# LayerNorm, causal linear attention and FP8-rounded feed-forward layer with residuals

A Trainium2 kernel in raw Bass, and a series of changes to it. Each change is traced through the code, then its result is given.

The kernel walks 64 tiles of 128 tokens, and each of the five queues runs its own unrolled loop over the tiles, with only semaphore counts to order one queue against another. The tensor engine makes transposes, projections, key-value updates and output products in a ring of four PSUM tensors `R`, where `take` waits for the reader of the take four places earlier, while `S` holds scores and attention outputs. `sm` is the left operand of `values`: masked scores from the vector engine in one half of its rows and queries from the scalar engine in the other. `v1` is the right operand, a ring of five slots with value rows, a ones column for the denominator, and the running `state` or `mid` copied in by `spread`. The gpsimd queue applies the norms and sets up the constants, and the sync queue moves data, including the DMA transposes.

## The inputs

The reference program's inputs, by name, type and shape:

~~~text
L0_attn_x: float32 [8, 1024, 512]
L0_attn_W_attn: float32 [512, 1536]
L0_attn_b_attn: float32 [1536]
L0_attn_W_proj: float32 [512, 512]
L0_attn_b_proj: float32 [512]
L0_ffn_weight: float32 [512, 512]
L0_ffn_bias: float32 [512]
~~~

## The kernel

This version passes the check below.

~~~python
from contextlib import ExitStack
import concourse.bass as bass
from concourse import mybir
ALU = mybir.AluOpType
ACT = mybir.ActivationFunctionType
AX = mybir.AxisListType
F32 = mybir.dt.float32
F16 = mybir.dt.float16
BF16 = mybir.dt.bfloat16
F8 = mybir.dt.float8e4
I32 = mybir.dt.int32
D = 512
B = 8
T = 1024
P = 128
HALF = P // 2
W = 33
NT = B * T // P
NB = NT // 4
PER = T // P
LN_EPS = 1e-5
DEN_EPS = 1e-6
NX = 14
NR = 4
NV = 5
ORDER = (0, 4, 1, 5, 2, 6, 3, 7, 8, 9, 10, 11)
ORDER_0 = (0, 1, 2, 3, 4, 5, 6, 7, 8, 9, 10, 11)
FEATURES = (0, 4, 1, 5, 2, 6, 3, 7)
FEATURES_0 = (0, 1, 2, 3, 4, 5, 6, 7)
XB_ORDER = (*(m for n in range(8) for m in (n + 8, n)), *range(16, NT))
def qkv_count(j, i):
    return 12 * j + (ORDER if j else ORDER_0).index(i) + 1
def phi_count(j, i):
    return 8 * j + (FEATURES if j else FEATURES_0).index(i) + 1
def xb_count(m):
    return XB_ORDER.index(m) + 1
def tail(n):
    return n >= NT - 4
def chunks(n):
    j, c = divmod(n, 4)
    if n < NT - 5:
        return [(j + 1, 3 * c), (j + 1, 3 * c + 1)], [(j + 1, 3 * c + 2)]
    return [(NB - 1, 9 + n - (NT - 5))] if n < NT - 2 else [], []
class Engine:
    def __init__(self, e):
        self.e = e
        self.seen = {}
    def wait_ge(self, sem, value):
        if self.seen.get(sem.name, 0) < value:
            self.e.wait_ge(sem, value)
            self.seen[sem.name] = value
def build(nc, x_d, wa_d, ba_d, wp_d, bp_d, wf_d, bf_d, out_d):
    ctx = ExitStack()
    with ctx:
        def sb(name, shape, dt):
            return ctx.enter_context(nc.sbuf_tensor(name, shape, dt))
        def psum(name):
            return ctx.enter_context(nc.psum_tensor(name, [P, 512], F32))
        def sem(name):
            return ctx.enter_context(nc.semaphore(f"s_{name}"))
        xs = sb("xs", [P, NX, D], F32)
        xn = sb("xn", [P, 2, D], F32)
        xnhl = sb("xnhl", [P, 4, 2, D], F16)
        xt = [sb(f"xt{i}", [P, 8, D], F16) for i in range(2)]
        qk = [sb(f"qk{i}", [P, 8, D], F32) for i in range(2)]
        v1 = sb("v1", [P, NV, 2, 16, W], F32)
        ktok = sb("ktok", [P, 2, D], F32)
        rel = sb("rel", [P, 2, D], F32)
        state = sb("state", [P, 2, 4 * W], F32)
        mid = sb("mid", [P, 4 * W], F32)
        den = sb("den", [P, 16], F32)
        y = sb("y", [P, D], F32)
        yhl = sb("yhl", [P, 2, 2, D], F16)
        yt = sb("yt", [P, 2, 8, P], F16)
        x2 = sb("x2", [P, 2, D], F32)
        x28 = sb("x28", [P, D], F8)
        x2b = sb("x2b", [P, 2, D], BF16)
        x2t = sb("x2t", [P, 2, 4, P], BF16)
        o16 = sb("o16", [P, 2, D], F16)
        wh = sb("wh", [P, 4, 3 * D], F16)
        wl = sb("wl", [P, 4, 3 * D], F16)
        wph = sb("wph", [P, 4, D], F16)
        wpl = sb("wpl", [P, 4, D], F16)
        wft = sb("wft", [P, 4, D], BF16)
        raw = sb("raw", [P, 3, 4, D], F32)
        causal = sb("causal", [P, HALF], F32)
        ident = sb("ident", [P, P], F32)
        bqk = sb("bqk", [P, 8], F32)
        bv = sb("bv", [P, D], F32)
        bp = sb("bp", [P, D], F32)
        bf = sb("bf", [P, D], F32)
        half = sb("half", [P, 1], F32)
        st1 = sb("st1", [P, 4, 12], F32)
        st2 = sb("st2", [P, 4, 12], F32)
        wm = sb("wm", [P, 36], F32)
        R = [psum(f"R{i}") for i in range(NR)]
        S = ctx.enter_context(nc.psum_tensor("S", [P, 4, D], F32))
        Y = S[:, :, 4 * HALF:4 * HALF + 4 * W]
        UN = [wm[:, 7 * i + 4:7 * i + 5] for i in range(4)]
        UP = [wm[:, 7 * i + 5:7 * i + 6] for i in range(4)]
        UN_V, UN_P = wm[:, 33:34], wm[:, 34:35]
        raw_p = xs[:, NX - 4:NX, :]
        w_f = raw[:, 0, :, :]
        w_8 = raw[:, 1, 0:2, :].rearrange("p a n -> p (a n)").bitcast(F8).rearrange("p (i k n) -> p i k n", i=2, k=4)
        w_lo, w_hi = w_8[:, 0, :, :], w_8[:, 1, :, :]
        sm = raw[:, 2, :, :].rearrange("p h (a m) -> p h a m", a=2)
        w_b = raw[:, 1, 2:4, :].rearrange("p a n -> p (a n)").bitcast(BF16).rearrange("p (k n) -> p k n", k=4)
        s_x = [sem(f"xi{i}") for i in range(NX)]
        s_out = [sem(f"xo{i}") for i in range(NX)]
        s_wa = [sem(f"wa{i}") for i in range(3)]
        s_wf, s_wp, s_bqk, s_bva, s_bias = sem("wf"), sem("wp"), sem("bqk"), sem("bva"), sem("bias")
        s_wft = sem("wft")
        s_xt = [sem(f"xt{t}") for t in range(4)]
        s_yt = [sem(f"yt{i}") for i in range(2)]
        s_x2t = [sem(f"x2t{i}") for i in range(2)]
        s_t1, s_qkv, s_score, s_ktr, s_delta = sem("t1"), sem("qkv"), sem("score"), sem("ktr"), sem("delta")
        s_av, s_ty, s_proj, s_ffn, s_t2, s_most = sem("av"), sem("ty"), sem("proj"), sem("ffn"), sem("t2"), sem("most")
        s_xth, s_size, s_wh, s_relu, s_whi = sem("xth"), sem("size"), sem("wh"), sem("relu"), sem("whi")
        s_xhi, s_ktok, s_q, s_wph, s_spread = sem("xhi"), sem("ktok"), sem("q"), sem("wph"), sem("spread")
        s_x28, s_x2b, s_yh, s_yth, s_o16 = sem("x28"), sem("x2b"), sem("yh"), sem("yth"), sem("o16")
        s_bn1, s_var1, s_bn2, s_var2 = sem("bn1"), sem("var1"), sem("bn2"), sem("var2")
        s_peak, s_all, s_range, s_up = sem("peak"), sem("all"), sem("range"), sem("up")
        s_xtl, s_wl, s_wfd, s_phi, s_vs, s_bv = sem("xtl"), sem("wl"), sem("wfd"), sem("phi"), sem("vs"), sem("bv")
        s_xlo, s_v, s_wpl, s_smd = sem("xlo"), sem("v"), sem("wpl"), sem("smd")
        s_mid, s_state, s_den, s_dinv, s_y, s_ytl = sem("mid"), sem("state"), sem("den"), sem("dinv"), sem("y"), sem("ytl")
        s_x1, s_res = sem("x1"), sem("res")
        s_ident, s_causal, s_half, s_wfc = sem("ident"), sem("causal"), sem("half"), sem("wfc")
        s_rs1, s_xn, s_rs2, s_x2, s_xb, s_x1b = sem("rs1"), sem("xn"), sem("rs2"), sem("x2"), sem("xb"), sem("x1b")
        s_yl, s_blank, s_one = sem("yl"), sem("blank"), sem("one")
        bank = {}
        def four(t):
            return t.rearrange("p (g m) -> p g m", g=4)
        def heads(t):
            return t.rearrange("p (h i) -> p h i", h=16)
        def scored(a):
            rows = half_rows(a)
            return S[rows, :, 0:4 * HALF].rearrange("p h (g t) -> p h g t", g=4)
        def causal_over(a):
            return causal[half_rows(a), :].unsqueeze(1).unsqueeze(1).broadcast_to([HALF, 4, 4, HALF])
        def parts(n):
            j, c = divmod(n, 4)
            return qk[j % 2], v1[:, n % NV, :, :, :], j, c
        def half_rows(a):
            return slice(a * HALF, (a + 1) * HALF)
        def tokens(n, a):
            c = n % 4
            return slice(c * P + a * HALF, c * P + (a + 1) * HALF), half_rows(a)
        block = ctx.enter_context(nc.Block())
        @block.tensor
        def _(e):
            pe = Engine(e)
            ring = {"n": 0, "free": [None] * NR}
            def take(key, freed, value):
                r = ring["n"] % NR
                ring["n"] += 1
                if ring["free"][r]:
                    pe.wait_ge(*ring["free"][r])
                ring["free"][r] = (freed, value)
                bank[key] = R[r]
                return R[r]
            def matmul(out, a, b, start, stop):
                return e.matmul(out, a, b, start=start, stop=stop, skip_group_check=True)
            def transposes(out, ins):
                for i, a in enumerate(ins):
                    last = e.transpose(out[:, i * P:(i + 1) * P], a, ident[:, :])
                return last
            def t1(m):
                out = take(("t1", m), s_xtl, m + 1)
                pe.wait_ge(s_ident, 2)
                pe.wait_ge(s_xn, m + 1)
                transposes(out, [xn[:, m % 2, k * P:(k + 1) * P] for k in range(4)]).then_inc(s_t1, 1)
            def most(i):
                out = take(("most", i), s_all, i + 1)
                pe.wait_ge(s_ident, 2)
                if i == 2:
                    pe.wait_ge(s_peak, 1)
                else:
                    pe.wait_ge(s_size, min(i, 2) + 1)
                matmul(out[:, 0:P], wm[:, 7 * i:7 * i + 1].broadcast_to([P, P]), ident[:, :], True, True).then_inc(s_most, 1)
            def proj_qkv(j, i):
                t = i - 8
                xh, xl = xt[j % 2][:, 0:4, :], xt[j % 2][:, 4:8, :]
                if i < 8:
                    out = take(("qkv", j, i), s_relu, phi_count(j, i))
                    for t in range(4):
                        if j:
                            pe.wait_ge(s_xt[t], 16 * j)
                    cols = slice(i * P, (i + 1) * P)
                    if i or j:
                        pe.wait_ge(s_wl, i // 2 + 1)
                        mms = [(a[:, k, cols], b[:, k, :]) for k in range(4) for a, b in ((wh, xh), (wh, xl), (wl, xh))]
                    else:
                        pe.wait_ge(s_wh, 1)
                        pe.wait_ge(s_xth, 4)
                        mms = [(a[:, k, cols], b[:, k, :]) for a, b in ((wh, xh), (wh, xl), (wl, xh)) for k in range(4)]
                else:
                    out = take(("qkv", j, i), s_v, 4 * j + t + 1)
                    if j:
                        pe.wait_ge(s_xt[t], 16 * j)
                    pe.wait_ge(s_wl, 6)
                    cols = slice(t * P, (t + 1) * P)
                    mms = [(a[:, k, cols], b[:, k, 2 * D:]) for k in range(4)
                           for a, b in ((xh, wh), (xh, wl), (xl, wh))]
                for m, (a, b) in enumerate(mms):
                    if i == j == 0 and m == 4:
                        pe.wait_ge(s_xtl, 4)
                    if i == j == 0 and m == 8:
                        pe.wait_ge(s_wl, 1)
                    mm = matmul(out[:, :], a, b, m == 0, m == 11)
                mm.then_inc(s_qkv, 1)
            def k_tokens(n):
                src, v, j, c = parts(n)
                cols = slice(c * P, (c + 1) * P)
                out = take(("ktok", n), s_ktok, n + 1)
                for g in range(4):
                    pe.wait_ge(s_phi, phi_count(j, 4 + g))
                transposes(out, [src[:, 4 + g, cols] for g in range(4)]).then_inc(s_ktr, 1)
            def update(n):
                src, v, j, c = parts(n)
                passes = n % PER < PER - 1
                out = [take(("delta", n, 0), s_mid, n + 1)]
                if passes:
                    out.append(take(("delta", n, 1), s_state, n + 2))
                pe.wait_ge(s_ktok, n + 1)
                pe.wait_ge(s_v, n + 1)
                for g in range(4):
                    for a in range(len(out)):
                        rows = tokens(n, a)[1]
                        for h in range(4):
                            at = 4 * g + h
                            mm = matmul(out[a][32 * h:32 * h + 32, g * W:(g + 1) * W],
                                        ktok[rows, n % 2, 32 * at:32 * at + 32], v[rows, a, at, :], True, True)
                mm.then_inc(s_delta, 1)
            def scores(n):
                src, v, j, c = parts(n)
                if n:
                    pe.wait_ge(s_y, n)
                for g in range(4):
                    pe.wait_ge(s_phi, phi_count(j, g))
                    pe.wait_ge(s_phi, phi_count(j, 4 + g))
                    for a in range(2):
                        cols, out = tokens(n, a)
                        for h in range(4):
                            rows = slice(32 * h, 32 * h + 32)
                            mm = matmul(S[out, h, g * HALF:(g + 1) * HALF], src[rows, 4 + g, cols], src[rows, g, cols],
                                        True, True)
                mm.then_inc(s_score, 1)
            def values(n):
                src, v, j, c = parts(n)
                pe.wait_ge(s_smd, n + 1)
                pe.wait_ge(s_q, n + 1)
                pe.wait_ge(s_v, n + 1)
                pe.wait_ge(s_spread, n + 1)
                for g in range(4):
                    for h in range(4):
                        for a in range(2):
                            mm = matmul(Y[half_rows(a), h, g * W:(g + 1) * W], sm[:, h, a, g * HALF:(g + 1) * HALF],
                                        v[:, a, 4 * g + h, :], True, True)
                mm.then_inc(s_av, 1)
            def t_y(n):
                out = take(("ty", n), s_ytl, n - NT + 5)
                pe.wait_ge(s_y, n + 1)
                transposes(out, [y[:, h * P:(h + 1) * P] for h in range(4)]).then_inc(s_ty, 1)
            def proj(n):
                out = take(("proj", n), s_x1, n + 1)
                pe.wait_ge(s_wpl, 1)
                if tail(n):
                    pe.wait_ge(s_yth, n - NT + 5)
                    pe.wait_ge(s_ytl, n - NT + 5)
                else:
                    pe.wait_ge(s_yt[n % 2], 16 * (n // 2 + 1))
                mms = [(a + h, b, h) for a, b in ((0, wph), (0, wpl), (4, wph)) for h in range(4)]
                for i, (k, b, h) in enumerate(mms):
                    mm = matmul(out[:, :], yt[:, n % 2, k, :], b[:, h, :], i == 0, i == 11)
                mm.then_inc(s_proj, 1)
            def t2(n):
                if n >= NT - 2:
                    out = take(("t2", n), s_x28, n + 1)
                    pe.wait_ge(s_x2, n + 1)
                    transposes(out, [x2[:, n % 2, k * P:(k + 1) * P] for k in range(4)]).then_inc(s_t2, 1)
            def ffn(n):
                out = take(("ffn", n), s_o16, n + 1)
                pe.wait_ge(s_wft, 64)
                if n >= NT - 2:
                    pe.wait_ge(s_x2b, n + 1)
                else:
                    pe.wait_ge(s_x2t[n % 2], 16 * (n // 2 + 1))
                for k in range(4):
                    mm = matmul(out[:, :], x2t[:, n % 2, k, :], wft[:, k, :], k == 0, k == 3)
                mm.then_inc(s_ffn, 1)
            def ahead(made):
                for j, s in made:
                    proj_qkv(j, ORDER[s])
            for m in range(4):
                t1(m)
            most(0)
            for i in range(12):
                proj_qkv(0, i)
                if i in (0, 2, 11):
                    most((0, 2, 11).index(i) + 1)
                if i == 9:
                    k_tokens(0)
            update(0)
            for n in range(NT + 2):
                j, c = divmod(n, 4)
                if n < NT:
                    scores(n)
                    ahead(chunks(n)[0])
                    if tail(n - 1):
                        t_y(n - 1)
                    if n + 1 < NT:
                        k_tokens(n + 1)
                    if n:
                        ahead(chunks(n)[1])
                    values(n)
                    if n + 1 < NT:
                        update(n + 1)
                    if n == 0:
                        ahead(chunks(n)[1])
                if 1 <= n <= NT:
                    proj(n - 1)
                if n == NT - 1:
                    t_y(n)
                if n >= 2:
                    t2(n - 2)
                    ffn(n - 2)
        @block.scalar
        def _(e):
            act = Engine(e)
            def copy(out, in_, **more):
                return e.activation(out, in_, ACT.Copy, **more)
            def phi(j, i):
                dst = qk[j % 2]
                u = phi_count(j, i) - 1
                act.wait_ge(s_qkv, qkv_count(j, i))
                act.wait_ge(s_bqk, 16)
                if j >= 2:
                    act.wait_ge(s_av, 4 * j - 4)
                e.activation(dst[:, i, :], bank["qkv", j, i][:, :], ACT.Exp, scale=UN[i // 4], bias=bqk[:, i:i + 1])
                if u >= 2:
                    act.wait_ge(s_phi, u - 1)
                e.activation(rel[:, u % 2, :], bank["qkv", j, i][:, :], ACT.Relu, scale=UN[i // 4],
                             bias=bqk[:, i:i + 1]).then_inc(s_relu, 1)
            def attn_size(i):
                cols = slice(i * D, (i + 1) * D)
                act.wait_ge(s_wa[i], 16)
                e.activation(wl[:, :, cols].bitcast(BF16), raw[:, i, :, :], ACT.Abs,
                             accum_out=wm[:, 7 * i:7 * i + 1]).then_inc(s_size, 1)
            def proj_size():
                act.wait_ge(s_wp, 64)
                e.activation(wpl[:, :, :].bitcast(BF16), raw_p, ACT.Abs, accum_out=wm[:, 21:22]).then_inc(s_size, 1)
            def attn_weight(i):
                cols = slice(i * 256, (i + 1) * 256)
                of = slice(i % 2 * 256, i % 2 * 256 + 256)
                act.wait_ge(s_up, i // 2 + 1)
                copy(wh[:, :, cols], raw[:, i // 2, :, of], scale=UP[i // 2]).then_inc(s_wh, 1)
            def proj_weight():
                act.wait_ge(s_up, 4)
                copy(wph[:, :, :], raw_p, scale=UP[3]).then_inc(s_wph, 1)
            def ffn_half():
                act.wait_ge(s_wl, 4)
                act.wait_ge(s_wfc, 4)
                copy(w_hi, w_f, scale=0.5, saturate=False).then_inc(s_whi, 1)
            def ln1_parts(m):
                act.wait_ge(s_xn, m + 1)
                if m >= 8:
                    act.wait_ge(s_xt[m % 4], 16 * (m // 4 - 1))
                copy(xnhl[:, m % 4, 0, :], xn[:, m % 2, :]).then_inc(s_xhi, 1)
            def k_tokens(n):
                act.wait_ge(s_ktr, n + 1)
                if n >= 2:
                    act.wait_ge(s_delta, n - 1)
                copy(ktok[:, n % 2, :], bank["ktok", n][:, :]).then_inc(s_ktok, 1)
            def queries(n):
                src, v, j, c = parts(n)
                for g in range(4):
                    act.wait_ge(s_phi, phi_count(j, g))
                act.wait_ge(s_wl, 6)
                if n:
                    act.wait_ge(s_av, n)
                for a in range(2):
                    for p in range(2):
                        q = src[half_rows(p), 0:4, tokens(n, a)[0]].unsqueeze(1).broadcast_to([HALF, 2, 4, HALF])
                        dst = sm[half_rows(1 - a), 2 * p:2 * p + 2, a, :].rearrange("p h (g t) -> p h g t", g=4)
                        made = copy(dst, q)
                made.then_inc(s_q, 1)
            def spread(n):
                v = v1[:, n % NV, :, :, :].rearrange("p a (g h) w -> p a g h w", g=4)
                act.wait_ge(s_one, 2)
                if n >= NV:
                    act.wait_ge(s_av, n - NV + 1)
                for a in range(2):
                    act.wait_ge(*((s_mid, n + 1) if a else (s_state, n + 1)))
                    held = mid if a else state[:, n % 2, :]
                    for h in range(4):
                        at, rows = HALF * (1 - a) + 32 * (h % 2), slice(32 * h, 32 * h + 32)
                        made = copy(v[at:at + 32, a, :, h, :], held[rows, :].rearrange("p (g w) -> p g w", g=4))
                made.then_inc(s_spread, 1)
            def t2(n):
                i = n % 2
                if n >= NT - 2:
                    act.wait_ge(s_t2, n - NT + 3)
                    act.wait_ge(s_x2b, n)
                    copy(x28[:, :], bank["t2", n][:, :], saturate=False).then_inc(s_x28, 1)
                    act.wait_ge(s_x28, n + 1)
                    act.wait_ge(s_ffn, n - 1)
                    copy(x2t[:, i, :, :], four(x28[:, :])).then_inc(s_x2b, 1)
                    return
                act.wait_ge(s_x2, n + 1)
                if n:
                    act.wait_ge(s_x2b, n)
                copy(x28[:, :], x2[:, i, :], saturate=False).then_inc(s_x28, 1)
                act.wait_ge(s_x28, n + 1)
                if n >= 2:
                    act.wait_ge(s_x2t[i], 16 * (n // 2))
                copy(x2b[:, i, :], x28[:, :]).then_inc(s_x2b, 1)
            def values(n):
                if not tail(n):
                    act.wait_ge(s_y, n + 1)
                    if n >= 2:
                        act.wait_ge(s_yt[n % 2], 16 * (n // 2))
                    copy(yhl[:, n % 2, 0, :], y[:, :]).then_inc(s_yh, 1)
            def t_y(n):
                act.wait_ge(s_ty, n - NT + 5)
                act.wait_ge(s_proj, n - 1)
                copy(yt[:, n % 2, 0:4, :], four(bank["ty", n][:, :])).then_inc(s_yth, 1)
            def ffn(n):
                act.wait_ge(s_ffn, n + 1)
                if n >= 2:
                    act.wait_ge(s_res, n - 1)
                copy(o16[:, n % 2, :], bank["ffn", n][:, :]).then_inc(s_o16, 1)
            def ahead(made):
                for j, s in made:
                    if s < 8:
                        phi(j, ORDER[s])
            def t1(m):
                act.wait_ge(s_t1, m + 1)
                copy(xt[0][:, 0:4, m * P:(m + 1) * P], four(bank["t1", m][:, :])).then_inc(s_xth, 1)
            t1(0)
            t1(1)
            t1(2)
            attn_size(0)
            t1(3)
            attn_weight(0)
            attn_weight(1)
            attn_size(1)
            phi(0, 0)
            attn_weight(2)
            attn_weight(3)
            phi(0, 1)
            ln1_parts(4)
            phi(0, 2)
            ln1_parts(5)
            phi(0, 3)
            attn_weight(4)
            phi(0, 4)
            attn_weight(5)
            phi(0, 5)
            ln1_parts(6)
            phi(0, 6)
            ln1_parts(7)
            phi(0, 7)
            queries(0)
            k_tokens(0)
            proj_size()
            ffn_half()
            for n in range(NT + 2):
                j, c = divmod(n, 4)
                if n < NT:
                    if n == 0:
                        spread(n)
                        proj_weight()
                    if n >= 2:
                        t2(n - 2)
                    if n:
                        queries(n)
                    ahead(chunks(n)[0][:1])
                    if n:
                        spread(n)
                    if n + 8 < NT:
                        ln1_parts(n + 8)
                    ahead(chunks(n)[0][1:])
                    if tail(n - 1):
                        t_y(n - 1)
                    if n + 1 < NT:
                        k_tokens(n + 1)
                    if n:
                        ahead(chunks(n)[1])
                    values(n)
                    if n == 0:
                        ahead(chunks(n)[1])
                if n == NT - 1:
                    t_y(n)
                if n >= NT:
                    t2(n - 2)
                if n >= 2:
                    ffn(n - 2)
        @block.vector
        def _(e):
            dve = Engine(e)
            def stats(src, row, s_bn, s_var, n):
                e.bn_stats(row[:, 0:6], src).then_inc(s_bn, 1)
                dve.wait_ge(s_bn, 2 * n + 1)
                e.bn_aggr(row[:, 6:8], row[:, 0:6]).then_inc(s_bn, 1)
                dve.wait_ge(s_bn, 2 * n + 2)
                e.tensor_scalar(row[:, 8:9], row[:, 6:7], -1.0, None, ALU.mult)
                e.tensor_scalar(row[:, 9:10], row[:, 7:8], LN_EPS, None, ALU.add).then_inc(s_var, 1)
            def ln1(m):
                dve.wait_ge(s_x[m % NX], 16 * (m // NX + 1))
                if m >= 4:
                    dve.wait_ge(s_xn, m - 3)
                stats(xs[:, m % NX, :], st1[:, m % 4, :], s_bn1, s_var1, m)
            def phi(j, i):
                u = phi_count(j, i)
                dve.wait_ge(s_relu, u)
                e.scalar_tensor_tensor(qk[j % 2][:, i, :], qk[j % 2][:, i, :], 1.0, rel[:, (u - 1) % 2, :],
                                       ALU.min, ALU.add).then_inc(s_phi, 1)
            def v_out(j, t):
                dve.wait_ge(s_qkv, qkv_count(j, 8 + t))
                dve.wait_ge(s_bv, 1)
                n = 4 * j + t
                dve.wait_ge(s_one, 2)
                if n >= NV:
                    dve.wait_ge(s_av, n - NV + 1)
                for a in range(2):
                    rows = half_rows(a)
                    made = e.scalar_tensor_tensor(v1[rows, n % NV, a, :, 0:32], heads(bank["qkv", j, 8 + t][rows, :]),
                                                  UN_V[rows], heads(bv[rows, :]), ALU.mult, ALU.add)
                made.then_inc(s_v, 1)
            def scores(n):
                dve.wait_ge(s_score, n + 1)
                dve.wait_ge(s_causal, 3)
                if n:
                    dve.wait_ge(s_av, n)
                for a in range(2):
                    dst = sm[half_rows(a), :, a, :].rearrange("p h (g t) -> p h g t", g=4)
                    made = e.tensor_tensor(dst, scored(a), causal_over(a), ALU.mult)
                made.then_inc(s_smd, 1)
            def no_state():
                e.memset(state[:, 0, :], 0.0).then_inc(s_state, 1)
            def update(n):
                dve.wait_ge(s_delta, n + 1)
                dve.wait_ge(s_state, n + 1)
                dve.wait_ge(s_spread, n)
                e.tensor_tensor(mid[:, :], bank["delta", n, 0][:, 0:4 * W], state[:, n % 2, :], ALU.add).then_inc(s_mid, 1)
                if n % PER < PER - 1:
                    dve.wait_ge(s_mid, n + 1)
                    e.tensor_tensor(state[:, (n + 1) % 2, :], bank["delta", n, 1][:, 0:4 * W], mid[:, :],
                                    ALU.add).then_inc(s_state, 1)
                elif n + 1 < NT:
                    e.memset(state[:, (n + 1) % 2, :], 0.0).then_inc(s_state, 1)
            def values(n):
                out = Y.rearrange("p h (g w) -> p h g w", w=W)
                inv = den[:, :].rearrange("p (h g) -> p h g", h=4).unsqueeze(3)
                dve.wait_ge(s_av, n + 1)
                dve.wait_ge(s_y, n)
                e.tensor_scalar(inv, out[:, :, :, 32:33], DEN_EPS, None, ALU.add).then_inc(s_den, 1)
                dve.wait_ge(s_den, n + 1)
                e.reciprocal(den[:, :], den[:, :]).then_inc(s_dinv, 1)
                dve.wait_ge(s_dinv, n + 1)
                if tail(n - 1):
                    dve.wait_ge(s_ty, n - NT + 4)
                elif n:
                    dve.wait_ge(s_yl, n)
                    dve.wait_ge(s_yh, n)
                dst = y[:, :].rearrange("p (h g i) -> p h g i", h=4, g=4)
                e.tensor_tensor(dst, out[:, :, :, 0:32], inv.broadcast_to([P, 4, 4, 32]), ALU.mult).then_inc(s_y, 1)
            def t_y(n):
                dve.wait_ge(s_yth, n - NT + 5)
                e.tensor_tensor(yt[:, n % 2, 4:8, :], four(bank["ty", n][:, :]), yt[:, n % 2, 0:4, :],
                                ALU.subtract).then_inc(s_ytl, 1)
            def proj(n):
                x = xs[:, n % NX, :]
                dve.wait_ge(s_proj, n + 1)
                dve.wait_ge(s_xb, xb_count(n))
                e.scalar_tensor_tensor(x, bank["proj", n][:, :], UN_P, x, ALU.mult, ALU.add).then_inc(s_x1, 1)
                dve.wait_ge(s_x1, n + 1)
                if n >= 4:
                    dve.wait_ge(s_x2, n - 3)
                stats(x, st2[:, n % 4, :], s_bn2, s_var2, n)
            def ffn(n):
                x = xs[:, n % NX, :]
                dve.wait_ge(s_o16, n + 1)
                dve.wait_ge(s_x1b, n + 1)
                e.tensor_tensor(x, o16[:, n % 2, :], x, ALU.add).then_inc(s_res, 1)
            def ahead(made):
                for j, s in made:
                    if s < 8:
                        phi(j, ORDER[s])
                    else:
                        v_out(j, s - 8)
            def peak(src, dst, axes):
                return e.tensor_reduce(dst, src, axes, ALU.max, apply_absolute_value=True)
            def pow2(dst, src):
                return e.tensor_scalar(dst.bitcast(I32), src.bitcast(I32), 0x7F800000, None, ALU.bitwise_and)
            def scale(i):
                at = 7 * i
                dve.wait_ge(s_most, i + 1)
                e.tensor_reduce(wm[:, at + 1:at + 2], bank["most", i][:, 0:P], AX.X, ALU.max).then_inc(s_all, 1)
                dve.wait_ge(s_all, i + 1)
                e.tensor_scalar(wm[:, at + 2:at + 3], wm[:, at + 1:at + 2], 2.0 ** -80, 2.0 ** 80,
                                ALU.max, ALU.min).then_inc(s_range, 1)
                dve.wait_ge(s_range, 3 * i + 1)
                pow2(wm[:, at + 3:at + 4], wm[:, at + 2:at + 3]).then_inc(s_range, 1)
                dve.wait_ge(s_range, 3 * i + 2)
                e.tensor_scalar(wm[:, at + 4:at + 5], wm[:, at + 3:at + 4], 2.0 ** (-13 if i == 2 else -14), None,
                                ALU.mult).then_inc(s_range, 1)
                dve.wait_ge(s_range, 3 * i + 3)
                e.reciprocal(wm[:, at + 5:at + 6], wm[:, at + 4:at + 5]).then_inc(s_up, 1)
            def v_peak():
                dve.wait_ge(s_wa[2], 16)
                peak(raw[:, 2, :, :], wm[:, 14:15], AX.XY).then_inc(s_peak, 1)
            def t1_parts(m):
                cols = slice(m * P, (m + 1) * P)
                dve.wait_ge(s_xth, m + 1)
                e.tensor_tensor(xt[0][:, 4:8, cols], four(bank["t1", m][:, :]), xt[0][:, 0:4, cols],
                                ALU.subtract).then_inc(s_xtl, 1)
            def attn_weight(i):
                cols = slice(i * 256, (i + 1) * 256)
                of = slice(i % 2 * 256, i % 2 * 256 + 256)
                dve.wait_ge(s_wh, i + 1)
                e.scalar_tensor_tensor(wl[:, :, cols], raw[:, i // 2, :, of], UP[i // 2], wh[:, :, cols],
                                       ALU.mult, ALU.subtract).then_inc(s_wl, 1)
            def v_scale():
                dve.wait_ge(s_bva, 16)
                dve.wait_ge(s_up, 3)
                peak(bv[:, :], wm[:, 28:29], AX.X).then_inc(s_vs, 1)
                dve.wait_ge(s_vs, 1)
                e.scalar_tensor_tensor(wm[:, 29:30], wm[:, 17:18], 2.0 * D, wm[:, 28:29],
                                       ALU.mult, ALU.add).then_inc(s_vs, 1)
                dve.wait_ge(s_vs, 2)
                pow2(wm[:, 30:31], wm[:, 29:30]).then_inc(s_vs, 1)
                dve.wait_ge(s_vs, 3)
                e.tensor_scalar(wm[:, 31:32], wm[:, 30:31], 2.0 ** -14, None, ALU.mult).then_inc(s_vs, 1)
                dve.wait_ge(s_vs, 4)
                e.reciprocal(wm[:, 32:33], wm[:, 31:32]).then_inc(s_vs, 1)
                dve.wait_ge(s_vs, 5)
                e.tensor_tensor(UN_V, UN[2], wm[:, 32:33], ALU.mult)
                e.tensor_scalar(bv[:, :], bv[:, :], wm[:, 32:33], None, ALU.mult).then_inc(s_bv, 1)
            def proj_scale():
                scale(3)
                dve.wait_ge(s_up, 4)
                e.tensor_tensor(UN_P, UN[3], wm[:, 31:32], ALU.mult)
            def proj_weight():
                dve.wait_ge(s_wph, 1)
                e.scalar_tensor_tensor(wpl[:, :, :], raw_p, UP[3], wph[:, :, :],
                                       ALU.mult, ALU.subtract).then_inc(s_wpl, 1)
            def ffn_low():
                dve.wait_ge(s_wfc, 4)
                e.tensor_scalar(w_lo, w_f, 240.0, -240.0, ALU.min, ALU.max, saturate=False).then_inc(s_wfd, 1)
            def ffn_high():
                dve.wait_ge(s_whi, 1)
                dve.wait_ge(s_wfd, 1)
                e.scalar_tensor_tensor(w_hi, w_hi, 2.0, w_lo, ALU.mult, ALU.subtract, saturate=False).then_inc(s_wfd, 1)
            def ffn_round():
                dve.wait_ge(s_wfd, 2)
                e.tensor_scalar(w_hi, w_hi, 1.5 * 2.0 ** 23, -1.5 * 2.0 ** 23, ALU.add, ALU.add,
                                saturate=False).then_inc(s_wfd, 1)
            def ffn_sum():
                dve.wait_ge(s_wfd, 3)
                for f in range(4):
                    e.tensor_tensor(w_b[:, f, :], w_hi[:, f, :], w_lo[:, f, :], ALU.add).then_inc(s_wfd, 1)
            no_state()
            for m in range(4):
                ln1(m)
            t1_parts(0)
            t1_parts(1)
            t1_parts(2)
            scale(0)
            t1_parts(3)
            attn_weight(0)
            attn_weight(1)
            v_peak()
            scale(1)
            ln1(4)
            attn_weight(2)
            phi(0, 0)
            attn_weight(3)
            ln1(5)
            phi(0, 1)
            scale(2)
            phi(0, 2)
            ln1(6)
            attn_weight(4)
            phi(0, 3)
            ln1(7)
            attn_weight(5)
            phi(0, 4)
            v_scale()
            phi(0, 5)
            phi(0, 6)
            phi(0, 7)
            v_out(0, 0)
            v_out(0, 1)
            ffn_low()
            v_out(0, 2)
            v_out(0, 3)
            update(0)
            proj_scale()
            for n in range(NT + 2):
                j, c = divmod(n, 4)
                if n < NT:
                    if n + 8 < NT:
                        ln1(n + 8)
                    scores(n)
                    if n == 0:
                        ffn_high()
                    ahead(chunks(n)[0][:1])
                    ahead(chunks(n)[0][1:])
                    if tail(n - 1):
                        t_y(n - 1)
                    if n:
                        ahead(chunks(n)[1])
                    values(n)
                    if n + 1 < NT:
                        update(n + 1)
                    if n == 0:
                        ahead(chunks(n)[1])
                        proj_weight()
                        ffn_round()
                    if n == 1:
                        ffn_sum()
                if 1 <= n <= NT:
                    proj(n - 1)
                if n == NT - 1:
                    t_y(n)
                if n >= 2:
                    ffn(n - 2)
        @block.gpsimd
        def _(e):
            pool = Engine(e)
            def norm(dst, src, row, s_rs, s_done, n):
                e.tensor_tensor(row[:, 10:11], row[:, 9:10], half[:, :], ALU.pow).then_inc(s_rs, 1)
                pool.wait_ge(s_rs, n + 1)
                return e.tensor_scalar(dst, src, row[:, 8:9], row[:, 10:11], ALU.add, ALU.mult).then_inc(s_done, 1)
            def ln1(m):
                pool.wait_ge(s_var1, m + 1)
                pool.wait_ge(s_half, 1)
                if 2 <= m < 6:
                    pool.wait_ge(s_t1, m - 1)
                elif m >= 6:
                    pool.wait_ge(s_xlo, m - 5)
                norm(xn[:, m % 2, :], xs[:, m % NX, :], st1[:, m % 4, :], s_rs1, s_xn, m)
            def ln1_parts(m):
                pool.wait_ge(s_xhi, m - 3)
                if m >= 8:
                    pool.wait_ge(s_xt[m % 4], 16 * (m // 4 - 1))
                e.tensor_tensor(xnhl[:, m % 4, 1, :], xn[:, m % 2, :], xnhl[:, m % 4, 0, :],
                                ALU.subtract).then_inc(s_xlo, 1)
            def add_bp(m):
                x = xs[:, m % NX, :]
                pool.wait_ge(s_xn, m + 1)
                pool.wait_ge(s_bias, 32)
                e.tensor_tensor(x, x, bp[:, :], ALU.add).then_inc(s_xb, 1)
            def values(n):
                if not tail(n):
                    pool.wait_ge(s_yh, n + 1)
                    if n >= 2:
                        pool.wait_ge(s_yt[n % 2], 16 * (n // 2))
                    e.tensor_tensor(yhl[:, n % 2, 1, :], y[:, :], yhl[:, n % 2, 0, :], ALU.subtract).then_inc(s_yl, 1)
            def proj(n):
                x = xs[:, n % NX, :]
                pool.wait_ge(s_var2, n + 1)
                if n >= 2:
                    pool.wait_ge(s_x28, n - 1)
                norm(x2[:, n % 2, :], x, st2[:, n % 4, :], s_rs2, s_x2, n)
                pool.wait_ge(s_x2, n + 1)
                e.tensor_tensor(x, x, bf[:, :], ALU.add).then_inc(s_x1b, 1)
            e.memset(ident[:, :], 0.0).then_inc(s_ident, 1)
            pool.wait_ge(s_ident, 1)
            e.affine_select(out=ident[:, :], in_=ident[:, :], compare_op=ALU.not_equal, fill=1.0, base=0,
                            pattern=[[-1, P]], channel_multiplier=1).then_inc(s_ident, 1)
            e.memset(half[:, :], -0.5).then_inc(s_half, 1)
            for m in range(4):
                ln1(m)
            e.memset(causal[:, :], 1.0).then_inc(s_causal, 1)
            pool.wait_ge(s_causal, 1)
            e.affine_select(out=causal[:, :], in_=causal[:, :], compare_op=ALU.is_ge, fill=0.0, base=HALF,
                            pattern=[[1, HALF]], channel_multiplier=-1).then_inc(s_causal, 1)
            pool.wait_ge(s_causal, 2)
            e.affine_select(out=causal[0:HALF, :], in_=causal[0:HALF, :], compare_op=ALU.is_ge, fill=0.0, base=0,
                            pattern=[[1, HALF]], channel_multiplier=-1).then_inc(s_causal, 1)
            pool.wait_ge(s_causal, 3)
            e.memset(v1[:, :, :, :, :], 0.0).then_inc(s_blank, 1)
            pool.wait_ge(s_blank, 1)
            for a, base, step in ((0, -HALF, 1), (1, HALF - 1, -1)):
                ones = v1[:, :, a, :, 32:33].rearrange("p i h w -> p (i w) h")
                e.affine_select(out=ones, in_=ones, compare_op=ALU.is_ge, fill=1.0, base=base,
                                pattern=[[0, NV], [0, 16]], channel_multiplier=step).then_inc(s_one, 1)
            ln1(4)
            ln1_parts(4)
            ln1(5)
            ln1_parts(5)
            ln1(6)
            ln1(7)
            ln1_parts(6)
            ln1_parts(7)
            pool.wait_ge(s_wf, 16)
            for k in range(4):
                e.tensor_scalar(w_f[:, k, :], w_f[:, k, :], 448.0, -448.0, ALU.min, ALU.max).then_inc(s_wfc, 1)
            for n in range(NT + 1):
                if n < NT:
                    if n + 8 < NT:
                        ln1(n + 8)
                    if n + 8 < NT:
                        add_bp(n + 8)
                        ln1_parts(n + 8)
                    if n < 8:
                        add_bp(n)
                    values(n)
                if n >= 1:
                    proj(n - 1)
        @block.sync
        def _(e):
            sp = Engine(e)
            def load_x(m):
                if m >= NX:
                    sp.wait_ge(s_out[m % NX], 16 * (m // NX))
                elif m >= NX - 4:
                    sp.wait_ge(s_wpl, 1)
                e.dma_start(xs[:, m % NX, :], x_d[m * P:(m + 1) * P, :]).then_inc(s_x[m % NX], 16)
            def t1(m):
                j, t = divmod(m, 4)
                sp.wait_ge(s_xlo, m - 3)
                if j >= 2:
                    sp.wait_ge(s_qkv, qkv_count(j - 2, 8 + t))
                e.dma_start(xt[j % 2][:, :, t * P:(t + 1) * P], xnhl[:, t, :, :].rearrange("p a n -> p (a n)"),
                            transpose=True).then_inc(s_xt[t], 16)
            def t_y(n):
                if not tail(n):
                    sp.wait_ge(s_yl, n + 1)
                    if n >= 2:
                        sp.wait_ge(s_proj, n - 1)
                    e.dma_start(yt[:, n % 2, :, :], yhl[:, n % 2, :, :].rearrange("p a n -> p (a n)"),
                                transpose=True).then_inc(s_yt[n % 2], 16)
            def t2(n):
                if n < NT - 2:
                    sp.wait_ge(s_x2b, n + 1)
                    if n >= 2:
                        sp.wait_ge(s_ffn, n - 1)
                    e.dma_start(x2t[:, n % 2, :, :], x2b[:, n % 2, :], transpose=True).then_inc(s_x2t[n % 2], 16)
            def attn_weight(i):
                e.dma_start(raw[:, i, :, :],
                            wa_d[:, i * D:(i + 1) * D].rearrange("(k p) n -> p k n", p=P)).then_inc(s_wa[i], 16)
            for m in range(4):
                load_x(m)
            attn_weight(0)
            attn_weight(1)
            e.dma_start(bqk[:, :], ba_d[0:2 * D].rearrange("(i p) -> p i", p=P),
                        allow_slow_non_contiguous=True).then_inc(s_bqk, 16)
            attn_weight(2)
            load_x(4)
            load_x(5)
            e.dma_start(bv[:, :], ba_d[2 * D:3 * D].partition_broadcast(P)).then_inc(s_bva, 16)
            load_x(6)
            load_x(7)
            wp_h = wp_d.rearrange("(g h i) n -> h g i n", g=4, h=4)
            for h in range(4):
                e.dma_start(raw_p[:, h, :], wp_h[h]).then_inc(s_wp, 16)
            sp.wait_ge(s_wl, 2)
            e.dma_start(w_f, wf_d.rearrange("(k p) n -> p k n", p=P)).then_inc(s_wf, 16)
            load_x(8)
            load_x(9)
            e.dma_start(bp[:, :], bp_d.partition_broadcast(P)).then_inc(s_bias, 16)
            e.dma_start(bf[:, :], bf_d.partition_broadcast(P)).then_inc(s_bias, 16)
            for t in range(4):
                t1(4 + t)
            for n in range(NT + 2):
                if 1 <= n <= NT:
                    t_y(n - 1)
                if n >= 2:
                    t2(n - 2)
                if n + 8 < NT:
                    t1(n + 8)
                if n == 1:
                    for f in range(4):
                        sp.wait_ge(s_wfd, 4 + f)
                        e.dma_start(wft[:, :, f * P:(f + 1) * P], w_b[:, f, :], transpose=True).then_inc(s_wft, 16)
                if n + 10 < NT:
                    load_x(n + 10)
                if n >= 2:
                    m = n - 2
                    sp.wait_ge(s_res, m + 1)
                    e.dma_start(out_d[m * P:(m + 1) * P, :], xs[:, m % NX, :]).then_inc(s_out[m % NX], 16)
            for m in range(NT - NX, NT):
                sp.wait_ge(s_out[m % NX], 16 * (m // NX + 1))
_INS = ["L0_attn_x", "L0_attn_W_attn", "L0_attn_b_attn", "L0_attn_W_proj", "L0_attn_b_proj", "L0_ffn_weight",
        "L0_ffn_bias"]
def kernel(**inputs):
    import numpy as np
    import concourse.bacc as bacc
    from concourse.bass_utils import run_bass_kernel_spmd
    nc = bacc.Bacc("TRN2", target_bir_lowering=False, num_devices=1)
    arrays, args = {}, []
    for name in _INS:
        a = np.ascontiguousarray(inputs[name])
        if name == "L0_attn_x":
            a = a.reshape(B * T, D)
        arrays[f"in_{name}"] = a
        args.append(nc.dram_tensor(f"in_{name}", a.shape, mybir.dt.from_np(a.dtype), kind="ExternalInput").ap())
    args.append(nc.dram_tensor("out_0", (B * T, D), F32, kind="ExternalOutput").ap())
    build(nc, *args)
    r = run_bass_kernel_spmd(nc, [arrays], core_ids=[0])
    return r.results[0]["out_0"].reshape(B, T, D)
~~~

## The check

Each version is built for the chip and then run in the instruction-level simulator with its race detector on. The run must end, and the outputs must be finite and agree with the reference within bounds. A version can fail by a data race (a PSUM bank conflict among them), a semaphore race, a deadlock, NaN or inf, wrong values, a read of memory that it has not written, or a refusal by the build. The simulator fills memory that was never written with NaN and refuses most reads of bytes that still belong to an earlier tile.

## Change 1, to the kernel above

~~~diff
--- before.py
+++ after.py
@@ -460,23 +460,19 @@
             phi(0, 6)
             ln1_parts(7)
             phi(0, 7)
-            queries(0)
+            proj_size()
             k_tokens(0)
-            proj_size()
             ffn_half()
             for n in range(NT + 2):
                 j, c = divmod(n, 4)
                 if n < NT:
                     if n == 0:
-                        spread(n)
                         proj_weight()
                     if n >= 2:
                         t2(n - 2)
-                    if n:
-                        queries(n)
+                    queries(n)
                     ahead(chunks(n)[0][:1])
-                    if n:
-                        spread(n)
+                    spread(n)
                     if n + 8 < NT:
                         ln1_parts(n + 8)
                     ahead(chunks(n)[0][1:])
~~~

On the scalar queue, this change moves `queries(0)` and `spread(0)` to the loop's common positions, after `proj_weight()`, and puts `proj_size()` ahead of `k_tokens(0)`. Two things are to be checked: whether `spread(0)`, queued behind the first `phi` of `ahead(chunks(0)[0][:1])`, is reached without a circular wait, and whether `s_q` and `s_spread` still rise exactly once per `n` before `values(n)` reads `sm` and `v1`.

The scalar queue now runs `proj_size()`, `k_tokens(0)`, `ffn_half()`, `proj_weight()`, `queries(0)`, `phi(1, 0)`, `spread(0)`. `phi(1, 0)` waits for `s_qkv` at 13, raised by `proj_qkv(1, 0)`, which stands ahead of `values(0)` on the tensor queue. That projection is ring take 23 on `R3` and waits for `s_v` at 4, raised before the vector loop; `scores(0)` ahead of it needs only `s_phi` up to 8. `spread(0)` waits for `s_state` at 1 and `s_mid` at 1, from `no_state()` and `update(0)`, also before the vector loop. `proj_size()` needs only `s_wp` at 64 from DMAs issued with no wait in front. Nothing ahead of `spread(0)` needs `s_spread`, so it is reached.

`queries` increments `s_q` on the last of its four copies, `spread` increments `s_spread` on the last of its eight. With the early calls and the guards gone, each runs once for every `n` from 0 to 63, in rising order. Both counts are `n + 1` after tile `n`, exactly what `values(n)` awaits.

Verdict: it passes the check.

Result: the version passed the check.

## Change 2, to the kernel above

~~~diff
--- before.py
+++ after.py
@@ -519,12 +519,12 @@
                 dve.wait_ge(s_qkv, qkv_count(j, 8 + t))
                 dve.wait_ge(s_bv, 1)
                 n = 4 * j + t
-                dve.wait_ge(s_one, 2)
+                dve.wait_ge(s_blank, 2 * NV)
                 if n >= NV:
                     dve.wait_ge(s_av, n - NV + 1)
                 for a in range(2):
                     rows = half_rows(a)
-                    made = e.scalar_tensor_tensor(v1[rows, n % NV, a, :, 0:32], heads(bank["qkv", j, 8 + t][rows, :]),
+                    made = e.scalar_tensor_tensor(v1[n % NV][rows, a, :, 0:32], heads(bank["qkv", j, 8 + t][rows, :]),
                                                   UN_V[rows], heads(bv[rows, :]), ALU.mult, ALU.add)
                 made.then_inc(s_v, 1)
             def scores(n):
~~~

This change makes `v_out` wait for `s_blank` at `2 * NV` instead of `s_one` at 2, and writes its result through `v1[n % NV][rows, a, :, 0:32]`. Two things are to be checked: whether the increments of `s_blank` in the kernel add up to `2 * NV`, and whether the new index, applied to `v1` as declared, selects rows `rows` of slot `n % NV`.

`s_blank` has one increment in the kernel, `e.memset(v1[:, :, :, :, :], 0.0).then_inc(s_blank, 1)` on the gpsimd queue, outside any loop. It ends at 1, while `dve.wait_ge(s_blank, 2 * NV)` asks for 10 with `NV = 5`. `v_out(0, 0)` would stand at that wait for good, and `s_v` would stay at 0.

`v1` is one tensor, declared `sb("v1", [P, NV, 2, 16, W], F32)`, with the 128 partitions in dimension 0 and the five slots in dimension 1. `v1[n % NV]` therefore applies the slot number to the partitions and leaves the shape [5, 2, 16, 33]. The next index puts `rows`, which is `slice(0, 64)` for `a = 0`, on the dimension of five slots. The slice runs past its end, so the operand cannot be formed.

The index is the fault met first. It is evaluated in Python while the vector body is built, and the wait would hold only once the queues execute. The build stops in the first call, `v_out(0, 0)`.

Verdict: the build refuses it.

Result: the version was refused by the build.

~~~text
IndexError: slice (Some(0), Some(64), None) for dimension 0 is out of range [0, 5] for [5, 2, 16, 33]
  line 902, in kernel: build(nc, *args)
  line 498, in build: @block.vector
  line 693, in _: v_out(0, 0)
  line 527, in v_out: made = e.scalar_tensor_tensor(v1[n % NV][rows, a, :, 0:32], heads(bank["qkv", j, 8 + t][rows, :]),
~~~

## Change 3, to the kernel above

~~~diff
--- before.py
+++ after.py
@@ -460,15 +460,13 @@
             phi(0, 6)
             ln1_parts(7)
             phi(0, 7)
-            queries(0)
+            proj_size()
             k_tokens(0)
-            proj_size()
             ffn_half()
             for n in range(NT + 2):
                 j, c = divmod(n, 4)
                 if n < NT:
                     if n == 0:
-                        spread(n)
                         proj_weight()
                     if n >= 2:
                         t2(n - 2)
~~~

This change removes `queries(0)` and `spread(0)` from their places on the scalar queue, moves `proj_size()` ahead of `k_tokens(0)`, and leaves the loop's `if n:` guards as they are. Two things are to be checked: whether `s_q` reaches the count that `values(0)` on the tensor queue awaits, and whether `s_spread` reaches the counts that `values(0)` and the vector engine's `update(1)` await.

`queries` holds the only increment of `s_q`, and its remaining call sits under `if n:`, so the first one is `queries(1)` in iteration 1 of the scalar queue. Ahead of it in iteration 0 stands `values(0)`, which begins with `act.wait_ge(s_y, n + 1)`, a wait for `s_y` at 1.

The tensor queue passes `scores(0)`, two projections and `k_tokens(1)`, then enters `values(0)`. `s_smd` reaches 1 from the vector's `scores(0)`, and the next wait is `s_q` at 1 with the count at 0. The vector's `values(0)` waits for `s_av` at 1, which only that tensor step raises, and `s_y` rises only at the end of the vector step. The circle is closed: tensor waits for scalar, scalar for vector, vector for tensor.

`s_spread` is a second fault of the same kind. Its first increment is `spread(1)`, further back on the scalar queue, while `values(0)` and the vector's `update(1)` both need 1. It is never met, because `values(0)` waits for `s_q` first and `update(1)` is queued behind the vector's `values(0)`.

Verdict: it deadlocks.

Result: the version deadlocked.

~~~text
DeadlockException: Deadlock detected!
simulate(): machine quiescent with 12 timeline(s) still parked — deadlock:
  Core 0: ACT waits for DVE, DVE waits for PE, PE waits for ACT.
  Core 0: ACT is stuck at I-10822 (Activation, kernel.py:331): s_y (Sem193) is 0 and must be >= 1. DVE I-13553 (TensorTensor, kernel.py:565) would add 1, but comes 2 instructions after I-13549, where DVE is stuck; 63 more instructions would add to it.
  Core 0: DVE is stuck at I-13549 (TensorScalarPtr, kernel.py:555): s_av (Sem150) is 0 and must be >= 1. PE I-391 (Matmult, kernel.py:162) would add 1, but comes 32 instructions after I-359, where PE is stuck; 63 more instructions would add to it.
[cut]
~~~

## Change 4, on top of change 1

~~~diff
--- before.py
+++ after.py
@@ -253,8 +253,10 @@
                 pe.wait_ge(s_spread, n + 1)
                 for g in range(4):
                     for h in range(4):
-                        for a in range(2):
-                            mm = matmul(Y[half_rows(a), h, g * W:(g + 1) * W], sm[:, h, a, g * HALF:(g + 1) * HALF],
+                        for i in range(4):
+                            a, b = divmod(i, 2)
+                            at = g * HALF + 32 * b
+                            mm = matmul(Y[32 * i:32 * i + 32, h, g * W:(g + 1) * W], sm[:, h, a, at:at + 32],
                                         v[:, a, 4 * g + h, :], True, True)
                 mm.then_inc(s_av, 1)
             def t_y(n):
@@ -313,8 +315,6 @@
                     if n:
                         ahead(chunks(n)[1])
                     values(n)
-                    if n + 1 < NT:
-                        update(n + 1)
                     if n == 0:
                         ahead(chunks(n)[1])
                 if 1 <= n <= NT:
@@ -324,6 +324,8 @@
                 if n >= 2:
                     t2(n - 2)
                     ffn(n - 2)
+                if n + 1 < NT:
+                    update(n + 1)
         @block.scalar
         def _(e):
             act = Engine(e)
@@ -460,28 +462,29 @@
             phi(0, 6)
             ln1_parts(7)
             phi(0, 7)
+            queries(0)
+            k_tokens(0)
             proj_size()
-            k_tokens(0)
             ffn_half()
             for n in range(NT + 2):
                 j, c = divmod(n, 4)
                 if n < NT:
                     if n == 0:
+                        spread(n)
                         proj_weight()
                     if n >= 2:
                         t2(n - 2)
-                    queries(n)
-                    ahead(chunks(n)[0][:1])
-                    spread(n)
-                    if n + 8 < NT:
-                        ln1_parts(n + 8)
-                    ahead(chunks(n)[0][1:])
+                    ahead(chunks(n)[0])
                     if tail(n - 1):
                         t_y(n - 1)
                     if n + 1 < NT:
                         k_tokens(n + 1)
+                    if n + 8 < NT:
+                        ln1_parts(n + 8)
                     if n:
                         ahead(chunks(n)[1])
+                    if n + 1 < NT:
+                        queries(n + 1)
                     values(n)
                     if n == 0:
                         ahead(chunks(n)[1])
@@ -491,6 +494,8 @@
                     t2(n - 2)
                 if n >= 2:
                     ffn(n - 2)
+                if n + 1 < NT:
+                    spread(n + 1)
         @block.vector
         def _(e):
             dve = Engine(e)
@@ -652,9 +657,9 @@
                 dve.wait_ge(s_wfd, 2)
                 e.tensor_scalar(w_hi, w_hi, 1.5 * 2.0 ** 23, -1.5 * 2.0 ** 23, ALU.add, ALU.add,
                                 saturate=False).then_inc(s_wfd, 1)
-            def ffn_sum():
+            def ffn_sum(first, end):
                 dve.wait_ge(s_wfd, 3)
-                for f in range(4):
+                for f in range(first, end):
                     e.tensor_tensor(w_b[:, f, :], w_hi[:, f, :], w_lo[:, f, :], ALU.add).then_inc(s_wfd, 1)
             no_state()
             for m in range(4):
@@ -696,9 +701,11 @@
             for n in range(NT + 2):
                 j, c = divmod(n, 4)
                 if n < NT:
+                    scores(n)
+                    if n == 1:
+                        ffn_sum(0, 2)
                     if n + 8 < NT:
                         ln1(n + 8)
-                    scores(n)
                     if n == 0:
                         ffn_high()
                     ahead(chunks(n)[0][:1])
@@ -708,16 +715,17 @@
                     if n:
                         ahead(chunks(n)[1])
                     values(n)
-                    if n + 1 < NT:
-                        update(n + 1)
                     if n == 0:
                         ahead(chunks(n)[1])
-                        proj_weight()
-                        ffn_round()
-                    if n == 1:
-                        ffn_sum()
                 if 1 <= n <= NT:
                     proj(n - 1)
+                if n + 1 < NT:
+                    update(n + 1)
+                if n == 0:
+                    proj_weight()
+                    ffn_round()
+                if n == 1:
+                    ffn_sum(2, 4)
                 if n == NT - 1:
                     t_y(n)
                 if n >= 2:
~~~

This change splits the `values` matmuls into 32-row outputs, moves `update(n + 1)` later in its iteration and `queries(n + 1)` and `spread(n + 1)` into iteration `n`, and divides `ffn_sum`. Two things are to be checked: whether the waits on `s_av`, `s_q`, `s_spread`, `s_delta` and the `R` ring can all be met in the new queue orders, and whether each 32-row slice of `Y` takes its matching `sm` columns.

`values(n)` awaits `s_q` and `s_spread` at `n + 1`. For `n = 0` the scalar queue raises them by `queries(0)` before the loop and `spread(0)` at its head; afterwards iteration `n - 1` raises both. So `queries(n + 1)`, waiting for `s_av` at `n + 1`, blocks nothing that `values(n)` needs. `update(n + 1)` needs `s_ktok` at `n + 2`, from `k_tokens(n + 1)` earlier in the iteration; it raises `s_delta` to `n + 2`, the vector raises `s_mid`, and `spread(n + 1)` comes last.

A full iteration takes three projections and `ktok`, then `proj`, `ffn` and two `delta`. The later four wait for the readers of the earlier four, all ahead of `spread(n + 1)`; the next iteration's first four wait for `s_x1`, `s_o16`, `s_mid` and `s_state`. At `n = 61` the first `delta` waits for `s_ytl` at 1, from the vector's `t_y(60)`.

With `i = 2a + b`, output rows start at 64a + 32b, and `at` skips 32b columns of half `a`. The four slices cover 128 rows. `ffn_sum` adds 2 and 2, so `s_wfd` ends at 7.

Verdict: it passes the check.

Result: the version passed the check.

## Change 5, on top of change 1

~~~diff
--- before.py
+++ after.py
@@ -460,8 +460,9 @@
             phi(0, 6)
             ln1_parts(7)
             phi(0, 7)
+            queries(0)
+            k_tokens(0)
             proj_size()
-            k_tokens(0)
             ffn_half()
             for n in range(NT + 2):
                 j, c = divmod(n, 4)
~~~

This change adds `queries(0)` to the scalar queue before the loop and places `k_tokens(0)` ahead of `proj_size()`, leaving the loop body untouched. Two things are to be checked: whether `proj_size()`, queued behind `k_tokens(0)`, still raises `s_size` for `most(3)` without a circular wait, and whether `s_q` at `n + 1` means that every write of `sm` by `queries(n)` has finished when `values(n)` starts.

`k_tokens(0)` waits for `s_ktr` at 1. The tensor queue raises it at `i == 9`, before `most(3)` at `i == 11`, and that step needs `s_phi` up to 8 and ring slot `R1`, free at `s_relu` 7. Neither count depends on `proj_size()`, and `queries(0)` ahead needs only `s_phi` and `s_wl` at 6. So `proj_size()` is reached and brings `s_size` to 3 for `most(3)`.

The loop in the version it starts from calls `queries(n)` for every `n`, so `queries(0)` now runs twice and the loop call leaves `s_q` at `n + 2`. `s_q` at `n + 1` is thus met one call early. `values(n)` also waits for `s_spread` at `n + 1`, and `spread(n)` stands behind the loop's `queries(n)`. The Trainium skill, PSUM page, gives ScalarE a strict FIFO queue, so that count covers the copies into `sm`.

The second `queries(0)` rewrites the same bytes. `proj_weight()` before it waits for `s_up` at 4, which follows `most(3)`, hence `proj_size()`, queued after the first call. The two writes are ordered.

Verdict: it passes the check.

Result: the version passed the check.

## Change 6, to the kernel above

~~~diff
--- before.py
+++ after.py
@@ -468,7 +468,6 @@
                 j, c = divmod(n, 4)
                 if n < NT:
                     if n == 0:
-                        spread(n)
                         proj_weight()
                     if n >= 2:
                         t2(n - 2)
~~~

This change removes the `spread(0)` call at `n == 0` from the scalar queue and leaves the later `if n:` call as it is. Two things are to be checked: whether the part of `v1` slot 0 that carries `state` and `mid` holds its right contents when `values(0)` reads it, and whether `s_spread` reaches the counts that `values(n)` and the vector engine's `update(n)` await.

`spread(0)` copies `state[:, 0, :]` into rows 64 to 127 of the `a = 0` part of slot 0, and `mid` into rows 0 to 63 of the `a = 1` part. Without it those rows keep the zeros of the gpsimd memset. `no_state()` makes the state zero as well, but `mid` carries the key-value sums of the tile's first half, so the second half would lose them. This second fault is not reached, because `values(0)` waits before it reads.

`spread` holds the only increment of `s_spread`, and the call that remains sits under `if n:`. The first increment is therefore `spread(1)` in scalar iteration 1, behind `values(0)`, which waits for `s_y` at 1. On the tensor queue `values(0)` gets `s_smd`, `s_q` and `s_v` at 1, then stands at `pe.wait_ge(s_spread, n + 1)` with the count at 0.

The vector's `values(0)` waits for `s_av` at 1 from that tensor step, and `s_y` rises only after it. Scalar waits for vector, vector for tensor, tensor for scalar. The vector's `update(1)`, needing `s_spread` at 1, is queued behind.

Verdict: it deadlocks.

Result: the version deadlocked.

~~~text
DeadlockException: Deadlock detected!
simulate(): machine quiescent with 53 timeline(s) still parked — deadlock:
  core 0 I-10826: parked on SemWait { wait: SyncWait { sync_type: semaphore, id: 193, ant_name: Some("s_y"), wait_mode: sem_ge_imm, wait_value: Some(1), wait_reg: None }, receive_overhead_ns: 8 }
  core 0 I-10828: parked on DeviceAcquire { device: Engine { engine: Activation, component: WAIT_STAGE }, role: OTHER, parts: DeviceParts { mask: 65535, mode: 0 } }
  core 0 I-10830: parked on DeviceAcquire { device: Engine { engine: Activation, component: WAIT_STAGE }, role: OTHER, parts: DeviceParts { mask: 65535, mode: 0 } }
  core 0 I-10832: parked on DeviceAcquire { device: Engine { engine: Activation, component: WAIT_STAGE }, role: OTHER, parts: DeviceParts { mask: 65535, mode: 0 } }
[cut]
~~~
